# A change to a kernel

A Trainium2 kernel in raw Bass. Each change is traced through the code before it is run; then its result is given, and at the end why.

## The inputs

From the reference program:

~~~python
kernel_name = 'mk_gnn_preln_d4_gnn_r16_819a9d'
~~~

The reference program's inputs, by name, type and shape:

~~~text
x: float32 [6250, 96]
src: int32 [100000]
dst: int32 [100000]
edge_attr_32: float32 [100000, 32]
edge_type_8: int32 [100000]
L0_gnn_We: float32 [32, 96]
L0_gnn_be: float32 [96]
L0_gnn_W1: float32 [96, 96]
L0_gnn_b1: float32 [96]
L0_gnn_W2: float32 [96, 96]
L0_gnn_b2: float32 [96]
L0_gnn_gamma: float32 [96]
L0_gnn_beta: float32 [96]
L1_gnn_t_emb: float32 [1, 384]
L1_gnn_W1: float32 [96, 96]
L1_gnn_b1: float32 [96]
L1_gnn_W2: float32 [96, 96]
L1_gnn_b2: float32 [96]
L1_gnn_We: float32 [384, 96]
L1_gnn_be: float32 [96]
L2_gnn_weights: float32 [2, 8, 8, 12, 12]
L2_gnn_loop_w: float32 [2, 96, 96]
L2_gnn_bias: float32 [2, 96]
~~~

## The kernel

This version passes the check below. Parts that the changes do not touch are left out, as marked.

~~~python
import concourse.bass as bass
from concourse import mybir
from contextlib import ExitStack
F32, I32 = mybir.dt.float32, mybir.dt.int32
F16, BF16, F8 = mybir.dt.float16, mybir.dt.bfloat16, mybir.dt.float8e4
U8, U16 = mybir.dt.uint8, mybir.dt.uint16
ALU, ACT = mybir.AluOpType, mybir.ActivationFunctionType
X = mybir.AxisListType.X
P = 128
N, D, E = 6250, 96, 100000
NB = -(-N // P)
LAST = N - (NB - 1) * P
W = NB * D
ED = 32
RELS, BASES = 8, 8
SUB = D // BASES
# ... lines 17 to 20 left out
EC = E // P
ER = E - EC * P
ECP = EC + 1
# ... lines 24 to 26 left out
MC = 11
MCH = EC // MC
RING_S = 4
assert MCH * MC == EC and MCH % RING_S == RING_S - 1
GT = 8
SLOTS = 4
T = 832
# ... lines 34 to 37 left out
RW = 4 + D
RS = D + 1
SW = 2
BANK = 512
# ... lines 42 to 47 left out
ZEROS = 80
WEIGHTS = 4 + 2 * (BASES + 2) + 4 + 4 + 4 + 2
SB = 7
SG = NB // SB
# ... lines 52 to 61 stand in the diff
PAIRS = 1152
PER_SLOT = 12
PAIR_RING = 12
HERE = 6
IN_FLIGHT = 3
LAG = 2
PHASES = ((4, 192), (8, 576), (12, T))
# ... lines 69 to 82 left out
        self.sem, self.value, self.kept = sem, 0, []
# ... lines 84 to 89 left out
        self.at = self.value
    def leave(self, trips):
        before, per = self.kept.pop()
        self.value = before + per * trips
def build(nc, x, src, dst, edge_attr_32, edge_type_8, L0_gnn_We, L0_gnn_be, L0_gnn_W1, L0_gnn_b1,
# ... lines 95 to 97 left out
    with ctx:
        ctx.enter_context(nc.allow_non_contiguous_dma("small weights, transposed on the way"))
        def sb(name, shape, dt=F32):
            return ctx.enter_context(nc.sbuf_tensor(name, shape, dt))
        def sem(name):
            return ctx.enter_context(nc.semaphore(name))
        rec_dst = nc.dram_tensor("rec_dst", (P * T, RW), I32).ap()
        rec_src = nc.dram_tensor("rec_src", (P * T, SW), I32).ap()
        table = nc.dram_tensor("node_table", (P * NB, D), F32).ap()
# ... lines 107 to 113 stand in the diff
        rec_dst_rows = rec_dst.rearrange("(p t) w -> p (t w)", p=P)
        rec_src_rows = rec_src.rearrange("(p t) w -> p (t w)", p=P)
        xs = sb("x_residual", [P, W])
        h = sb("h", [P, W])
        acc_and_n = sb("edge_sums", [P, NB * RS])
        acc = acc_and_n[:, 0:W]
        tab = sb("own_term", [P, W])
        hT_whole = sb("h_transposed", [P, NB * P])
# ... lines 122 to 132 left out
        def halves(a, lo, n):
            return a[:, lo:lo + (n + 1) // 2].bitcast(BF16)[:, 0:n]
        def work(k, dt=F32):
            whole, k = (tab, k) if k < 6 else (hT_whole, k)
# ... lines 137 to 140 left out
        ints = {"src": work(0, I32), "dst": work(1, I32), "type": work(2, I32)}
        blk = {"src": work(3), "dst": work(4)}
        cum, eq, pos_f = work(5), work(6, I32), work(7)
        zero_row = acc[:, 0:ECP]
# ... lines 145 to 165 stand in the diff
        rec_in = sb("records_in", [P, SLOTS, GT, RW], I32)
        rec_flat = rec_in[:, :, :, :].rearrange("p s t w -> p (s t w)").bitcast(F32)
# ... lines 168 to 177 stand in the diff
        stage_pos = stage_pos_flat[:, 0:RING_S * MC].rearrange("p (s c) -> p s c", s=RING_S)
# ... lines 179 to 224 left out
        before = sb("before", [P, P])
# ... lines 226 to 231 left out
        ident16 = sb("ident_16", [P, P], BF16)
        after = sb("after", [P, 4 * P], BF16)
# ... lines 234 to 239 stand in the diff
        cell_first = sb("cell_first_tile", [NB, SG])
# ... lines 241 to 257 left out
        cols = sb("L0_columns", [D, 4])
        rw = [sb(f"relation_W{i}", [D, RELS * D]) for i in range(2)]
# ... lines 260 to 273 left out
        ends = sb("ends", [P, NB])
# ... lines 275 to 287 left out
        bcol = sb("bcol", [D, 4])
# ... lines 289 to 304 left out
        psum = ctx.enter_context(nc.psum_tensor("bank", [P, 8 * BANK], F32))
        banks = [psum[:, i * BANK:(i + 1) * BANK] for i in range(8)]
# ... lines 307 to 310 left out
        message_bank = psum[:, 6 * BANK:8 * BANK]
        message_sums = message_bank.rearrange("p (i w) -> p i w", w=P)[:, :, 0:RS]
# ... lines 313 to 319 stand in the diff
        x_in = sem("x_in")
# ... lines 321 to 335 left out
        ea_used = sem("ea_used")
        staged = sem("staged")
# ... lines 338 to 361 stand in the diff
        last_scattered = sem("last_scattered")
# ... lines 363 to 415 left out
        mlp_ps2 = sem("mlp_ps2")
# ... lines 417 to 423 stand in the diff
        proj_ps = sem("proj_ps")
# ... lines 425 to 441 left out
        def by_node(s, lo=0, hi=NB):
# ... lines 443 to 460 left out
        def _(sp):
            for name, a in (("dst", dst), ("src", src), ("type", edge_type_8)):
                sp.dma_start(ints[name][:, 0:EC], a[0:EC * P].rearrange("(p c) -> p c", p=P)).then_inc(edges_in, 16)
# ... lines 464 to 470 stand in the diff
            def load_ea(slot, at, read):
                if read is not None:
                    sp.wait_ge(ea_read, read)
                sp.dma_start(ea_in[:, slot, :], ea_cols[:, bass.ds(at, MC * ED)]).then_inc(ea_arrived[slot], 16)
            for n in range(RING_S):
                load_ea(n, n * MC * ED, None)
            for j in range(4):
                sp.dma_start(we_diag[j * ED:(j + 1) * ED, j * D:(j + 1) * D], L0_gnn_We).then_inc(weights_in, 16)
            for l in range(2):
                for b in range(BASES):
                    to = rw[l][b * SUB:(b + 1) * SUB, :].rearrange("i (r c) -> i r c", r=RELS)[:, :, b * SUB:(b + 1) * SUB]
                    sp.dma_start(to, L2_gnn_weights[l, :, b, :, :].rearrange("r i o -> i r o")).then_inc(weights_in, 16)
                sp.dma_start(lw[l][:, :], L2_gnn_loop_w[l, :, :]).then_inc(weights_in, 16)
                sp.dma_start(bias2[:, l, :], L2_gnn_bias[l:l + 1, :].broadcast_to([P, D])).then_inc(weights_in, 16)
            for to, a in ((w1a, L0_gnn_W1), (w2a, L0_gnn_W2), (w1b, L1_gnn_W1), (w2b, L1_gnn_W2)):
                sp.dma_start(to[:, :], a).then_inc(weights_in, 16)
            for j, a in enumerate((L0_gnn_b1, L0_gnn_b2, L0_gnn_gamma, L0_gnn_beta)):
                sp.dma_start(cols[:, j:j + 1], a.rearrange("(p c) -> p c", c=1)).then_inc(weights_in, 16)
            for to, a in ((be_row, L0_gnn_be), (b1_row, L1_gnn_b1), (b2_row, L1_gnn_b2), (be1_row, L1_gnn_be)):
# ... lines 490 to 496 stand in the diff
                sp.dma_start(rec_src_rows[:, k * T:(k + 1) * T], zeros[:, 0:T].bitcast(I32)).then_inc(rec_zero, 16)
            with sp.Fori(0, MCH // RING_S - 1) as i:
# ... lines 499 to 504 left out
            sp.wait_ge(ea_read, MCH - RING_S + 1)
            sp.dma_start(ea_in[0:ER, RING_S - 1, 0:ED], edge_attr_32[EC * P:E, :]).then_inc(ea_arrived[RING_S - 1], 16)
# ... lines 507 to 521 left out
            at = PHASES[0][1]
# ... lines 523 to 593 left out
        def _(pool):
# ... lines 595 to 620 left out
                                 allow_small_or_imprecise_dtypes=True))
# ... lines 622 to 627 stand in the diff
            def scatter_dst(slot, number):
                pool.wait_ge(staged, number)
# ... lines 630 to 633 left out
            pool.wait_ge(rec_zero, 16 * (ZEROS + 2))
# ... lines 635 to 694 left out
        def _(act):
            def std(number, lo=0, hi=NB):
# ... lines 697 to 725 stand in the diff
                nc.scalar.copy(eaT[0:3 * ED, 2 * P:3 * P], edge_T[0:3 * ED, 2 * P:3 * P]).then_inc(ea_kept, 1)
                if scattered_before is not None:
                    act.wait_ge(scattered[slot], scattered_before)
                act.wait_ge(ea_out, n + 1)
                for k in range(3):
                    m = min(4, MC - 4 * k)
                    last = nc.scalar.copy(stage[:, slot, 4 * k:4 * k + m, 4:RW].bitcast(F32),
                                          edge_out[k][:, 0:m * D].rearrange("p (c f) -> p c f", f=D))
                last.then_inc(ea_used, 1)
            def put_together(slot, at_col):
                nc.scalar.copy(stage[:, slot, :, 0:1], srow[:, bass.ds(at_col, MC)].unsqueeze(2))
                nc.scalar.copy(stage[:, slot, :, 1:2], rrow[:, bass.ds(at_col, MC)].unsqueeze(2))
# ... lines 738 to 777 stand in the diff
            act.wait_ge(ea_out, MCH + 1)
            nc.scalar.copy(stage[0:ER, RING_S - 1, 0, 4:RW].bitcast(F32), edge_out[0][0:ER, 0:D])
            nc.scalar.copy(stage[0:ER, RING_S - 1, 0, 0:1], srow[0:ER, EC:ECP])
            nc.scalar.copy(stage[0:ER, RING_S - 1, 0, 1:2], rrow[0:ER, EC:ECP])
            nc.scalar.copy(stage[0:ER, RING_S - 1, 0, 2:3].bitcast(F32), dloc[0:ER, EC:ECP])
            nc.scalar.copy(stage[0:ER, RING_S - 1, 0, 3:4].bitcast(F32), sloc[0:ER, EC:ECP]).then_inc(last_staged, 1)
# ... lines 784 to 791 left out
            def keep_cells(row, parity):
                ends = limits_of(act, cell_ends, row * SG, SG, 1, PAIRS + PAIR_RING)
                for g in range(SG):
                    q = row * SG + g
                    at = 2 * ((parity + g) % IN_FLIGHT)
# ... lines 797 to 817 left out
            def keep_transposed(n):
                for q in range(NT):
                    act.wait_ge(hT_ps, n * NT + q + 1)
                    w = min(4, NB - 4 * q) * P
                    nc.scalar.copy(hT[:, q * BANK:q * BANK + w], tbank[q % 2][0:D, 0:w]).then_inc(hT_sb, 1)
            keep_transposed(0)
            for q in range(NT):
# ... lines 825 to 827 left out
                nc.scalar.activation(hT[:, at_q], part[q % 2][0:D, 0:w], ACT.Relu, bias=cols[:, 0:1]).then_inc(mlp_hid, 1)
                act.wait_ge(mlp_ps2, q + 1)
# ... lines 830 to 836 stand in the diff
                nc.scalar.activation(hT[:, at_q], hT[:, at_q], ACT.Relu, bias=bcol[:, 2:3],
                                     scale=bcol[:, 1:2]).then_inc(bn_out, 1)
# ... lines 839 to 843 left out
            def transform(l):
                std_at = {PARTS[0][0] + 8: 1, PARTS[0][0] + 16: 2}
                for lo, hi in PARTS:
# ... lines 847 to 851 left out
                    for b in range(lo, hi):
# ... lines 853 to 858 left out
                        pair = part if r % 2 else pbank
# ... lines 860 to 941 left out
        def _(pe):
            pe.sem_inc(rows_free, SLOTS * GT)
            pe.wait_ge(consts, CONSTS)
            def edge_product(slot, n, arrived):
                pe.wait_ge(ea_arrived[slot], arrived)
                for k in range(3):
                    m = min(4, MC - 4 * k) * ED
                    last = nc.tensor.transpose(edge_T[0:m, k * P:(k + 1) * P],
                                               ea_in[:, slot, 4 * k * ED:4 * k * ED + m], ident[:, :])
                last.then_inc(ea_read, 1)
            def edge_product_end(n, used):
                pe.wait_ge(ea_kept, n + 1)
                if used is not None:
                    pe.wait_ge(ea_used, used)
                for k in range(3):
                    m = min(4, MC - 4 * k)
                    last = nc.tensor.matmul(edge_out[k][:, 0:m * D], eaT[0:m * ED, k * P:(k + 1) * P],
                                            we_diag[0:m * ED, 0:m * D], start=True, stop=True)
                last.then_inc(ea_out, 1)
            def sort_sums(k):
# ... lines 962 to 968 left out
                for half in range(2):
                    last = nc.tensor.matmul(part[half][0:1, 0:T // 2], ones[0:NB, 0:1],
# ... lines 971 to 980 stand in the diff
                if i >= 2:
                    pe.wait_ge(counted_sb, i - 1)
                for c in range(KC):
                    last = nc.tensor.matmul(count_bank[i % 2][0:NB, c * SG:(c + 1) * SG], of_block[:, i % 2, c, :],
                                            of_group[:, i * KC + c, :], start=True, stop=True)
                last.then_inc(of_block_used, 1)
# ... lines 987 to 1053 stand in the diff
            pe.wait_ge(ea_kept, MCH + 1)
            pe.wait_ge(ea_used, MCH)
            nc.tensor.matmul(edge_out[0][0:ER, 0:D], eaT[0:ED, 0:ER], we_diag[0:ED, 0:D], start=True,
# ... lines 1057 to 1097 left out
            def pair_sums(k0, q, at):
                for k in range(PER_SLOT):
# ... lines 1100 to 1104 left out
                    for j in range(2):
                        last = nc.tensor.matmul(psum[:, bass.ds(at[k] + j * BANK, HALF)], place_oh[i],
                                                code_oh[i][:, j * HALF:(j + 1) * HALF], start=False, stop=True,
                                                skip_group_check=True)
# ... lines 1109 to 1113 left out
            for rounds, _ in PHASES:
                with pe.Fori(0, rounds) as it:
                    for g in range(SLOTS):
                        G = (it + (LAG + at_round)) * SLOTS + g
                        at, q, tiles_at = targets_of(G, True)
# ... lines 1119 to 1213 left out
            with pe.If(over_most == 0):
# ... lines 1215 to 1232 left out
                def turn(row, g):
# ... lines 1234 to 1244 left out
                    if g == SLOTS - 1:
                        pe.wait_ge(turn_kept, row * TURNS + TURNS + 1)
                        pe.sem_inc(begun, 1)
                        for q in range(TURNS):
                            w = min(4, NB - 4 * q) * P
                            last = nc.tensor.matmul(banks[7][0:TURNS, 0:w], count_in_row[:, TURNS - 1 - q:2 * TURNS - 1 - q],
                                                    turn_out[:, 4 * q * P:4 * q * P + w], start=False, stop=True,
                                                    skip_group_check=True)
# ... lines 1253 to 1315 left out
        def _(dve):
            chain = Count(dve_step)
            def then(ins):
                chain.step(ins)
                dve.wait_ge(chain.sem, chain.value)
            V = nc.vector
# ... lines 1322 to 1328 stand in the diff
            V.memset(minus_one[:, :], -1.0)
            V.memset(cell_zero[:, :], 0.0)
            V.memset(pair_w[:, 0, :], 1.0)
            V.memset(pair_w[:, 1, :], -float(SG - 1))
            V.memset(count_in_row[:, 0:TURNS - 1], 0.0)
# ... lines 1334 to 1341 stand in the diff
                chain.value = chain.value + hi - lo
# ... lines 1343 to 1351 left out
            def inverse_std(number, lo=0, hi=NB):
                dve.wait_ge(std_out, number)
# ... lines 1354 to 1362 left out
            def places_and_blocks(key, loc, row):
                then(V.memset(blk[key][:, EC:ECP], 2.0 * NB))
                then(V.memset(loc[:, EC:ECP], 0.0))
                for lo, hi, n in ((0, EC, P), (EC, ECP, ER)):
# ... lines 1367 to 1371 left out
                    if row is not None:
                        then(V.scalar_tensor_tensor(row[0:n, lo:hi], low[0:n, lo:hi], float(NB), high[0:n, lo:hi],
# ... lines 1374 to 1379 stand in the diff
            dve.sem_inc(blocks_ready, 1)
# ... lines 1381 to 1409 left out
            then(V.tensor_tensor(totT[:, :], endT[:, :], totT[:, :], ALU.subtract))
            then(V.tensor_scalar(totT[:, :], totT[:, :], float(P), None, ALU.mult))
            then(V.tensor_scalar(cell_end[:, :], cell_end[:, :], totT[:, 0:1], None, ALU.add))
# ... lines 1413 to 1443 stand in the diff
                then(V.tensor_scalar(tiles_dst[:, :], tiles_dst[:, :], float(NB), None, ALU.add))
                for half in range(2):
                    lo = PADT + half * (T // 2)
                    then(V.tensor_scalar(tiles_dst[0:1, lo:lo + T // 2], part[half][0:1, 0:T // 2], float(NB - 1), None, ALU.min))
                dve.sem_inc(tiles_known, 1)
            def sort(key):
# ... lines 1450 to 1476 left out
                then(V.tensor_scalar(low, low, P - 1, None, ALU.bitwise_and))
# ... lines 1478 to 1497 stand in the diff
            then(V.tensor_scalar(cell_i[:, :], cell_i[:, :], 7, None, ALU.logical_shift_right))
# ... lines 1499 to 1521 left out
            for i in range(3):
# ... lines 1523 to 1539 left out
                number = pair_cell.rearrange("a (s k) -> a s k", k=PER_SLOT)
# ... lines 1541 to 1618 left out
            for g in range(SLOTS):
                G = (LAG - 1) * SLOTS + g
# ... lines 1621 to 1625 left out
            for n, (rounds, hi) in enumerate(PHASES):
# ... lines 1627 to 1631 left out
                with dve.Fori(0, rounds) as it:
                    for g in range(SLOTS):
                        G = (it + (LAG + at_round)) * SLOTS + g
# ... lines 1635 to 1676 left out
            for q in range(NT):
                w = min(P * 4, N - q * BANK)
                dve.wait_ge(mlp_out, q + 1)
                V.bn_stats(bstats[:, q, :], hT[:, q * BANK:q * BANK + w]).then_inc(dve_step, 1)
# ... lines 1681 to 1683 left out
            V.tensor_scalar(bcol[:, 0:1], bmv[:, 1:2], 1e-5, None, ALU.add).then_inc(bn_in, 1)
            dve.wait_ge(bn_std, 1)
# ... lines 1686 to 1692 stand in the diff
                a = blocks(xs, q)
# ... lines 1694 to 1949 left out
~~~

## The check

Each version is built for the chip and then run in the instruction-level simulator with its race detector on. The run must end, and the outputs must be finite and agree with the reference within bounds. A version can fail by a data race, a semaphore race, a deadlock, NaN or inf, wrong values, a read of memory that it has not written, or a refusal by the build. The simulator fills memory that was never written with NaN and refuses most reads of bytes that still belong to an earlier tile.

## Change 1, to the kernel above

~~~diff
--- before.py
+++ after.py
@@ -52,10 +52,17 @@
 KC = 34
 KN = ECP // KC
 assert KN * KC == ECP and KN % 2 == 1
-QC = 4 * MC
-QN = EC // QC
-QL = ECP - QN * QC
-assert QN == 17 and QL == 3 * MC + 1 and QC * SG <= 512
+QC = 44
+QCHUNKS = -(-ECP // QC)
+CHUNK = tuple(min(QC, ECP - i * QC) for i in range(QCHUNKS))
+PAIR_COLS = ECP // 2
+ODD = 64
+KEYS = ODD + NB
+WIDE_END = 4 * SG
+HERE_PAIRS = 330
+KEY_BUFS, SAME_BUFS = 3, 4
+assert ECP % 2 == 0 and all(c % 2 == 0 for c in CHUNK) and NB <= ODD and HERE_PAIRS % (QC // 2) == 0
+assert QC // 4 * WIDE_END <= 512 and QC % 4 == 0
 assert SG * SB == NB and SG == 7
 GC = SB * P
 CELLS = NB * SG
@@ -107,7 +114,7 @@
         table_rel = nc.dram_tensor("relation_table", (P * NB * RELS, D), F32).ap()
         table_rows = table.rearrange("(p b) f -> p (b f)", p=P)
         table_rel_rows = table_rel.rearrange("(p b r) f -> p b (r f)", p=P, b=NB)
-        block_dram = nc.dram_tensor("target_blocks", (SG * P, P), BF16).ap()
+        block_dram = nc.dram_tensor("target_blocks", (ECP, P), BF16).ap()
         counts = nc.dram_tensor("edge_counts", (SG, P, NB * GC), U8).ap()
         counts_T = nc.dram_tensor("edge_counts_T", (SG, P, NB * GC), U8).ap()
         cell_dram = nc.dram_tensor("pairs_at_cell_end", (NB, SG), I32).ap()
@@ -145,21 +152,34 @@
         blk_d, blk_s, grp = halves(tab, 4301, ECP), halves(tab, ECP, ECP), halves(tab, ECP + 391, ECP)
         of_group = halves(tab, 2 * ECP, ECP * SG).rearrange("p (c g) -> p c g", g=SG)
         assert 2 * ECP + ECP * SG // 2 <= 4301 and 4301 + ECP // 2 <= W and 391 * 2 == ECP
+        STAGE = 4736
+        stage_room = sb("staged_records", [P, STAGE])
         rows = sb("rows", [P, SLOTS, GT, RS])
         flat = rows[:, :, :, :].rearrange("p s t w -> p (s t w)")
         low, high = flat[:, 0:ECP].bitcast(I32), flat[:, ECP:2 * ECP].bitcast(I32)
         low_t, high_t = hT_whole[:, 0:ECP].bitcast(I32), hT_whole[:, ECP:2 * ECP].bitcast(I32)
         cell_counts = hT_whole[0:NB, 0:SG * ECP].rearrange("p (g c) -> p g c", g=SG)
-        ends_hi = halves(acc, 0, SG * ECP)[0:NB, :].rearrange("p (g c) -> p g c", g=SG)
-        ends_lo = halves(flat, 0, SG * ECP)[0:NB, :].rearrange("p (g c) -> p g c", g=SG)
-        block_T = halves(hT_whole, 0, QC * P)
-        same = [halves(hT_whole, QC * P // 2 + i * BANK // 2, BANK) for i in range(3)]
-        at_sel = QC * P // 2 + 3 * BANK // 2
-        picked = hT_whole[:, at_sel:at_sel + QC * SG].rearrange("p (c g) -> p c g", g=SG)
-        place_f = hT_whole[:, at_sel + QC * SG:at_sel + QC * (SG + 1)]
-        place_i = hT_whole[:, at_sel + QC * (SG + 1):at_sel + QC * (SG + 2)].bitcast(I32)
-        place_h = hT_whole[:, at_sel + QC * (SG + 2):at_sel + QC * (SG + 3)].bitcast(I32)
-        assert SG * ECP <= NB * P and at_sel + QC * (SG + 3) <= NB * P
+        counts_pairs = hT_whole[:, 0:SG * ECP].rearrange("p (g q e) -> p g q e", g=SG, e=2)
+        ends_here = acc[:, 0:HERE_PAIRS * WIDE_END // 2]
+        ends_there = flat[:, 0:(PAIR_COLS - HERE_PAIRS) * WIDE_END // 2]
+        pair_ends = [(0, HERE_PAIRS, halves(ends_here, 0, HERE_PAIRS * WIDE_END)
+                      .rearrange("p (q e h g) -> p q e h g", e=2, h=2, g=SG)),
+                     (HERE_PAIRS, PAIR_COLS, halves(ends_there, 0, (PAIR_COLS - HERE_PAIRS) * WIDE_END)
+                      .rearrange("p (q e h g) -> p q e h g", e=2, h=2, g=SG))]
+        same = [halves(hT_whole, i * BANK // 2, BANK) for i in range(SAME_BUFS)]
+        at_sel = SAME_BUFS * BANK // 2
+        picked = hT_whole[:, at_sel:at_sel + 2 * QC * SG].rearrange("p (c h g) -> p c h g", h=2, g=SG)
+        at_place = at_sel + 2 * QC * SG
+        place_f = hT_whole[:, at_place:at_place + QC]
+        place_i = hT_whole[:, at_place + QC:at_place + 2 * QC].bitcast(I32)
+        place_h = hT_whole[:, at_place + 2 * QC:at_place + 3 * QC].bitcast(I32)
+        at_keys = at_place + 3 * QC
+        KEY_ROOM = QC // 2 * P * 3 // 2
+        key_room = [h[:, 0:KEY_ROOM], stage_room[:, 0:KEY_ROOM], hT_whole[:, at_keys:at_keys + KEY_ROOM]]
+        key_pair = [halves(a, 0, QC // 2 * P)[0:KEYS, :] for a in key_room]
+        key_each = [halves(a, QC // 2 * P // 2, QC * P)[0:KEYS, :].rearrange("p (q e n) -> p q e n", e=2, n=P)
+                    for a in key_room]
+        assert SG * ECP <= NB * P and at_keys + KEY_ROOM <= NB * P and KEY_ROOM <= W and len(key_room) == KEY_BUFS
         onehot = sb("onehot", [P, 2, GT * P])
         degree_rows = onehot[0:TURNS, 0, 0:BANK]
         idx_st = sb("staged_rows", [P, SLOTS, GT], I32)
@@ -168,10 +188,10 @@
         ea_in = rec_flat[:, 0:RING_S * MC * ED].rearrange("p (s w) -> p s w", s=RING_S)
         ZW = RW * T // ZEROS
         zeros = rec_flat[:, RING_S * MC * ED:RING_S * MC * ED + ZW]
-        block_rows = halves(rec_flat, RING_S * MC * ED + ZW, SG * P)
-        assert ZW * ZEROS == RW * T and ZW >= ECP and RING_S * MC * ED + ZW + SG * P // 2 <= SLOTS * GT * RW
-        STAGE = 4736
-        stage_flat = sb("staged_records", [P, STAGE])
+        BT = -(-PAIR_COLS // P)
+        block_rows = halves(rec_flat, RING_S * MC * ED + ZW, 2 * BT * P)
+        assert ZW * ZEROS == RW * T and ZW >= ECP and RING_S * MC * ED + ZW + BT * P <= SLOTS * GT * RW
+        stage_flat = stage_room
         stage = stage_flat[:, 0:RING_S * MC * RW].bitcast(I32).rearrange("p (s c w) -> p s c w", s=RING_S, c=MC)
         stage_src = stage_flat[:, 0:2 * CH * SW].bitcast(I32).rearrange("p (s c w) -> p s c w", s=2, c=CH)
         stage_pos_flat = sb("staged_record_rows", [P, 2 * CH], I32)
@@ -234,6 +254,7 @@
         blk_no = sb("block_numbers", [P, NB], BF16)
         grp_no = sb("group_numbers", [P, SG], BF16)
         part_no = sb("partition_number", [P, 1])
+        key_no = sb("key_of_partition", [P, 1])
         cell_tot = sb("cell_total", [NB, SG])
         cell_end = sb("cell_end", [NB, SG])
         cell_zero = sb("cell_zero", [NB, SG])
@@ -313,7 +334,10 @@
         assert GT * P == 2 * BANK and RS <= P and CELLS + 1 < 512 and IN_FLIGHT <= 4 and 2 * PER_SLOT <= 24 and 3 * GT <= 24
         def tile_sum(g, j):
             return wide[2 * (g % 2) + j // 4][:, (j % 4) * D:(j % 4 + 1) * D]
-        count_bank, same_bank, place_bank = banks[0:2], banks[0:2], banks[7]
+        count_bank, same_bank, place_banks = banks[0:2], banks[0:4], (psum[:, 4 * BANK:6 * BANK], psum[:, 6 * BANK:8 * BANK])
+        HALF_CHUNK = QC // 2
+        def place_bank(i, c):
+            return place_banks[i % 2][:, (c // HALF_CHUNK) * BANK + c % HALF_CHUNK * (2 * SG):][:, 0:2 * SG]
         edge_T, edge_out = banks[6], (banks[4], banks[5], banks[3])
         consts = sem("consts")
         edges_in = sem("edges_in")
@@ -338,24 +362,23 @@
         scattered = [sem(f"scattered{i}") for i in range(RING_S)]
         edges_again = sem("edges_again")
         edges_set = sem("edges_set")
-        zeros_made = sem("zeros_made")
         blocks_ready = sem("blocks_ready")
         blocks_ps = sem("blocks_ps")
         blocks_sb = sem("blocks_sb")
         blocks_out = sem("blocks_out")
-        block_row_in = sem("block_row_in")
+        block_row_in = [sem(f"block_row_in{i}") for i in range(KEY_BUFS)]
         of_block_ready = sem("of_block_ready")
         of_block_used = sem("of_block_used")
         counted_sb = sem("counted_sb")
         ends_ready = sem("ends_ready")
-        ends_hi_ready = sem("ends_hi_ready")
+        ends_kept = sem("ends_kept")
+        keys_zero = sem("keys_zero")
         ends_lo_ready = sem("ends_lo_ready")
         block_T_ready = sem("block_T_ready")
         same_ps = sem("same_ps")
         same_sb = sem("same_sb")
         places_ps = sem("places_ps")
         rows_made = sem("rows_made")
-        sums_zero = sem("sums_zero")
         s_staged = sem("s_staged")
         s_scattered = [sem(f"s_scattered{i}") for i in range(2)]
         last_staged = sem("last_staged")
@@ -417,7 +440,6 @@
         mlp_out = sem("mlp_out")
         bn_in = sem("bn_in")
         bn_std = sem("bn_std")
-        bn_ready = sem("bn_ready")
         bn_out = sem("bn_out")
         back_ps = sem("back_ps")
         back_used = sem("back_used")
@@ -464,7 +486,7 @@
             sp.wait_ge(edges_set, 1)
             for name, a in (("dst", dst), ("src", src), ("type", edge_type_8)):
                 sp.dma_start(ints[name][0:ER, EC:ECP], a[EC * P:E].rearrange("(p c) -> p c", c=1)).then_inc(edges_in, 16)
-            sp.wait_ge(memset_done, 1)
+            sp.wait_ge(memset_done, 2)
             sp.dma_start(blocks(xs)[:, 0:NB - 1, :], x[0:(NB - 1) * P, :].rearrange("(b p) f -> p b f", p=P)).then_inc(x_in, 16)
             sp.dma_start(blocks(xs)[0:LAST, NB - 1, :], x[(NB - 1) * P:N, :]).then_inc(x_in, 16)
             ea_cols = edge_attr_32[0:EC * P, :].rearrange("(p c) f -> p (c f)", p=P)
@@ -490,7 +512,7 @@
                 sp.dma_start(to[:, :], a.rearrange("(a f) -> a f", a=1).broadcast_to([P, D])).then_inc(weights_in, 16)
             sp.dma_start(we1[:, :, :], L1_gnn_We.rearrange("(c p) f -> p c f", p=P)).then_inc(weights_in, 16)
             sp.dma_start(t_col[:, :], L1_gnn_t_emb.rearrange("a (c p) -> p (a c)", p=P)).then_inc(weights_in, 16)
-            sp.wait_ge(zeros_made, 1)
+            sp.wait_ge(memset_done, 2)
             for k in range(ZEROS):
                 sp.dma_start(rec_dst_rows[:, k * ZW:(k + 1) * ZW], zeros.bitcast(I32)).then_inc(rec_zero, 16)
             for k in range(2):
@@ -622,6 +644,12 @@
             const(nc.gpsimd.iota(col_no[:, :], pattern=[[1, GC]], base=0, channel_multiplier=0,
                                  allow_small_or_imprecise_dtypes=True))
             assert made == CONSTS
+            nc.gpsimd.memset(key_room[1], 0.0)
+            nc.gpsimd.memset(key_room[0], 0.0)
+            nc.gpsimd.memset(ends_here, 0.0)
+            nc.gpsimd.memset(ends_there, 0.0).then_inc(keys_zero, 1)
+            pool.wait_ge(ends_lo_ready, 2 * len(pair_ends))
+            nc.gpsimd.memset(key_room[2], 0.0).then_inc(keys_zero, 1)
             def begin():
                 pool.sem_inc(begun, 1)
             at = bass.IndirectOffsetOnAxis
@@ -697,29 +725,54 @@
                 act.wait_ge(std_in, number)
                 nc.scalar.sqrt(rstd[:, lo:hi], rstd[:, lo:hi]).then_inc(std_out, 1)
             act.wait_ge(blocks_ps, 1)
-            nc.scalar.copy(block_rows[:, 0:BANK], edge_out[0][:, :])
-            nc.scalar.copy(block_rows[:, BANK:6 * P], edge_out[1][:, 0:2 * P])
-            nc.scalar.copy(block_rows[0:ECP - 6 * P, 6 * P:SG * P], edge_out[1][0:ECP - 6 * P, 2 * P:3 * P]).then_inc(blocks_sb, 1)
+            whole = PAIR_COLS // P * P
+            left = PAIR_COLS - whole
+            for e in range(2):
+                at_e = e * BT * P
+                nc.scalar.copy(block_rows[:, at_e:at_e + whole], edge_out[e][:, 0:whole])
+                last = nc.scalar.copy(block_rows[0:left, at_e + whole:at_e + BT * P], edge_out[e][0:left, whole:BT * P])
+            last.then_inc(blocks_sb, 1)
             act.wait_ge(blocks_sb, 1)
-            act.dma_start(block_dram[0:6 * P, :].rearrange("(j c) p -> c j p", j=6),
-                          block_rows[:, 0:6 * P].rearrange("c (j p) -> c j p", j=6)).then_inc(blocks_out, 16)
-            act.dma_start(block_dram[6 * P:ECP, :], block_rows[0:ECP - 6 * P, 6 * P:SG * P]).then_inc(blocks_out, 16)
+            for e in range(2):
+                at_e = e * BT * P
+                act.dma_start(block_dram[e * PAIR_COLS:e * PAIR_COLS + whole, :].rearrange("(j c) p -> c j p", c=P),
+                              block_rows[:, at_e:at_e + whole].rearrange("c (j p) -> c j p", p=P)).then_inc(blocks_out, 16)
+                act.dma_start(block_dram[e * PAIR_COLS + whole:(e + 1) * PAIR_COLS, :],
+                              block_rows[0:left, at_e + whole:at_e + BT * P]).then_inc(blocks_out, 16)
             for i in range(KN):
                 act.wait_ge(of_block_used, i + 1)
                 nc.scalar.copy(cell_counts[:, :, i * KC:(i + 1) * KC],
                                count_bank[i % 2][0:NB, 0:KC * SG].rearrange("p (c g) -> p g c", g=SG)).then_inc(counted_sb, 1)
+            def load_blocks(i):
+                q0, n = i * (QC // 2), CHUNK[i] // 2
+                for e in range(2):
+                    first = e * PAIR_COLS + q0
+                    act.dma_start(key_pair[i % KEY_BUFS][e * ODD:e * ODD + NB, 0:n * P],
+                                  block_dram[first:first + n, :].rearrange("(a c) p -> a (c p)", a=1)
+                                  .broadcast_to([NB, n * P])).then_inc(block_row_in[i % KEY_BUFS], 16)
+            act.wait_ge(keys_zero, 1)
+            act.wait_ge(blocks_out, 64)
+            load_blocks(0)
+            load_blocks(1)
             for g in range(SG):
                 act.wait_ge(ends_ready, g + 1)
-                nc.scalar.activation(ends_hi[:, g, :], cell_counts[:, g, :], ACT.Identity, scale=-1.0).then_inc(ends_hi_ready, 1)
-            def load_blocks(c0, n):
-                act.dma_start(block_T[0:NB, 0:n * P], block_dram[c0:c0 + n, :].rearrange("(a c) p -> a (c p)", a=1)
-                              .broadcast_to([NB, n * P])).then_inc(block_row_in, 16)
-            def keep_same(at, columns):
-                for j in range(-(-columns // 4)):
-                    w = min(4, columns - 4 * j) * P
-                    act.wait_ge(same_ps, at + j + 1)
-                    nc.scalar.activation(same[(j) % 3][:, 0:w], same_bank[j % 2][:, 0:w], ACT.Relu,
+                nc.scalar.copy(counts_pairs[ODD:KEYS, g, :, :], counts_pairs[0:NB, g, :, :]).then_inc(ends_kept, 1)
+            act.wait_ge(ends_kept, SG)
+            for lo, hi, pe_ in pair_ends:
+                for e in range(2):
+                    on = slice(e * ODD, e * ODD + NB)
+                    nc.scalar.activation(pe_[on, :, e, 0, :], counts_pairs[on, :, lo:hi, e].rearrange("p g q -> p q g"),
+                                         ACT.Identity, scale=-1.0).then_inc(ends_kept, 1)
+            def keep_same(i):
+                for j in range(-(-CHUNK[i] // 4)):
+                    n = i * (QC // 4) + j
+                    w = min(4, CHUNK[i] - 4 * j) * P
+                    act.wait_ge(same_ps, n + 1)
+                    nc.scalar.activation(same[n % SAME_BUFS][:, 0:w], same_bank[n % SAME_BUFS][:, 0:w], ACT.Relu,
                                          bias=minus_one[:, 0:1]).then_inc(same_sb, 1)
+                    if j == 2 and i >= 1 and i - 1 + KEY_BUFS < QCHUNKS:
+                        act.wait_ge(places_ps, i)
+                        load_blocks(i - 1 + KEY_BUFS)
             def keep_edges(slot, n, scattered_before=None):
                 act.wait_ge(ea_read, n + 1)
                 nc.scalar.copy(eaT[:, 0:2 * P], edge_T[:, 0:2 * P])
@@ -738,40 +791,18 @@
                 nc.scalar.copy(stage[:, slot, :, 2:3].bitcast(F32), dloc[:, bass.ds(at_col, MC)].unsqueeze(2))
                 nc.scalar.copy(stage[:, slot, :, 3:4].bitcast(F32), sloc[:, bass.ds(at_col, MC)].unsqueeze(2))
                 nc.scalar.copy(stage_pos[:, slot, :], record_row[:, bass.ds(at_col, MC)]).then_inc(staged, 1)
-            act.wait_ge(memset_done, 1)
-            act.wait_ge(blocks_out, 32)
-            act.wait_ge(ends_lo_ready, SG)
-            load_blocks(0, QC)
-            keep_edges(0, 0)
-            keep_edges(1, 1)
-            keep_same(0, QC)
-            act.wait_ge(places_ps, 1)
-            load_blocks(QC, QC)
-            keep_edges(2, 2)
-            keep_edges(3, 3)
-            act.wait_ge(rows_made, 1)
-            for n in range(RING_S):
-                put_together(n, n * MC)
-            keep_same(MC, QC)
-            act.wait_ge(places_ps, 2)
-            load_blocks(2 * QC, QC)
-            std(1)
-            def body(s, next_columns, after_columns):
-                keep_same((s + 1) * MC, next_columns)
-                act.wait_ge(places_ps, s + 2)
-                if after_columns:
-                    load_blocks((s + 2) * QC, after_columns)
-                act.wait_ge(rows_made, s + 1)
-                for slot in range(RING_S):
-                    keep_edges(slot, RING_S * s + slot, s * (16 * MC))
-                    put_together(slot, (RING_S * s + slot) * MC)
-            for s in range(1, QN):
-                body(s, QC if s < QN - 1 else QL, QC if s < QN - 2 else QL if s < QN - 1 else None)
-            act.wait_ge(rows_made, QN + 1)
-            for slot in range(MCH % RING_S):
-                n = MCH - MCH % RING_S + slot
-                keep_edges(slot, n, MCH // RING_S * (16 * MC))
-                put_together(slot, n * MC)
+            act.wait_ge(memset_done, 2)
+            act.wait_ge(ends_lo_ready, 2 * len(pair_ends))
+            act.wait_ge(keys_zero, 2)
+            load_blocks(2)
+            for i in range(QCHUNKS):
+                keep_same(i)
+            act.wait_ge(rows_made, QCHUNKS)
+            for n in range(MCH):
+                keep_edges(n % RING_S, n, n // RING_S * (16 * MC) if n >= RING_S else None)
+                put_together(n % RING_S, n * MC)
+                if n == 0:
+                    std(1)
             act.wait_ge(ea_read, MCH + 1)
             nc.scalar.copy(eaT[0:ED, 0:ER], edge_T[0:ED, 0:ER]).then_inc(ea_kept, 1)
             act.wait_ge(scattered[RING_S - 1], 16 * MC * (MCH // RING_S))
@@ -830,7 +861,7 @@
                 nc.scalar.activation(hT[:, at_q], part[2 + q % 2][0:D, 0:w], ACT.Identity, bias=cols[:, 1:2]).then_inc(mlp_out, 1)
             act.wait_ge(bn_in, 1)
             nc.scalar.sqrt(bcol[:, 0:1], bcol[:, 0:1]).then_inc(bn_std, 1)
-            act.wait_ge(bn_ready, 1)
+            act.wait_ge(bn_in, 2)
             for q in range(NT):
                 w = min(4, NB - 4 * q) * P
                 at_q = slice(q * BANK, q * BANK + w)
@@ -971,10 +1002,12 @@
                                             tile_ge[:, half * (T // 2):(half + 1) * (T // 2)], start=True, stop=True)
                 last.then_inc(off_ready, 1)
             pe.wait_ge(blocks_ready, 1)
-            for j in range(SG):
-                m = min(P, ECP - j * P)
-                last = nc.tensor.matmul(edge_out[j // 4][0:m, (j % 4) * P:(j % 4 + 1) * P], blk_d[:, j * P:j * P + m],
-                                        ident16[:, :], start=True, stop=True)
+            by_parity = blk_d.rearrange("p (q e) -> p e q", e=2)
+            for e in range(2):
+                for j in range(BT):
+                    m = min(P, PAIR_COLS - j * P)
+                    last = nc.tensor.matmul(edge_out[e][0:m, j * P:(j + 1) * P], by_parity[:, e, j * P:j * P + m],
+                                            ident16[:, :], start=True, stop=True)
             last.then_inc(blocks_ps, 1)
             for i in range(KN):
                 pe.wait_ge(of_block_ready, i + 1)
@@ -987,67 +1020,61 @@
             pe.wait_ge(tilesT_ready, 1)
             nc.tensor.matmul(tbank[1][0:NB, 0:1], upto[:, :], totT[:, :], start=True, stop=True).then_inc(endT_ready, 1)
             pe.wait_ge(weights_in, 16 * WEIGHTS)
-            def find_places(number, columns):
-                groups = -(-columns // 4)
-                pe.wait_ge(block_T_ready, number + 1)
-                def compare(j):
-                    w = min(4, columns - 4 * j)
-                    if j >= 2:
-                        pe.wait_ge(same_sb, number * MC + j - 1)
-                    bank = same_bank[j % 2]
-                    nc.tensor.matmul(bank[:, 0:w * P], ident16[:, :], after[:, 0:w * P], start=True, stop=False,
-                                     skip_group_check=True)
-                    for k in range(w):
-                        a = block_T[0:NB, (4 * j + k) * P:(4 * j + k + 1) * P]
-                        last = nc.tensor.matmul(bank[:, k * P:(k + 1) * P], a, a, start=False, stop=True,
+            groups = [(i, j) for i in range(QCHUNKS) for j in range(-(-CHUNK[i] // 4))]
+            def compare(n):
+                i, j = groups[n]
+                w = min(4, CHUNK[i] - 4 * j)
+                if j == 0:
+                    pe.wait_ge(block_T_ready, i + 1)
+                if n >= SAME_BUFS:
+                    pe.wait_ge(same_sb, n - SAME_BUFS + 1)
+                bank = same_bank[n % SAME_BUFS]
+                nc.tensor.matmul(bank[:, 0:w * P], ident16[:, :], after[:, 0:w * P], start=True, stop=False,
+                                 skip_group_check=True)
+                for k in range(w // 2):
+                    q = 2 * j + k
+                    last = nc.tensor.matmul(bank[:, 2 * k * P:2 * (k + 1) * P], key_pair[i % KEY_BUFS][:, q * P:(q + 1) * P],
+                                            key_each[i % KEY_BUFS][:, q, :, :].rearrange("p e n -> p (e n)"), start=False, stop=True,
+                                            skip_group_check=True)
+                last.then_inc(same_ps, 1)
+            def look_up(n):
+                i, j = groups[n]
+                if j == 0 and i >= 2:
+                    pe.wait_ge(rows_made, i - 1)
+                pe.wait_ge(same_sb, n + 1)
+                for k in range(min(4, CHUNK[i] - 4 * j) // 2):
+                    q = 2 * j + k
+                    lo, _, ends = pair_ends[0 if i * (QC // 2) + q < HERE_PAIRS else 1]
+                    to = place_bank(i, 2 * q)
+                    both = place_banks[i % 2][:, (2 * q // HALF_CHUNK) * BANK + 2 * q % HALF_CHUNK * (2 * SG):][:, 0:WIDE_END]
+                    nc.tensor.matmul(both, key_pair[i % KEY_BUFS][:, q * P:(q + 1) * P],
+                                     ends[0:KEYS, i * (QC // 2) + q - lo, :, :, :].rearrange("p e h g -> p (e h g)"),
+                                     start=True, stop=False, skip_group_check=True)
+                    for e in range(2):
+                        last = nc.tensor.matmul(place_bank(i, 2 * q + e)[:, 0:SG],
+                                                same[n % SAME_BUFS][:, (2 * k + e) * P:(2 * k + e + 1) * P],
+                                                of_group[:, i * QC + 2 * q + e, :], start=False, stop=True,
                                                 skip_group_check=True)
-                    last.then_inc(same_ps, 1)
-                compare(0)
-                compare(1)
-                if number:
-                    pe.wait_ge(rows_made, number)
-                for j in range(groups):
-                    pe.wait_ge(same_sb, number * MC + j + 1)
-                    for k in range(min(4, columns - 4 * j)):
-                        c = 4 * j + k
-                        to = place_bank[:, c * SG:(c + 1) * SG]
-                        nc.tensor.matmul(to, same[j % 3][:, k * P:(k + 1) * P],
-                                         of_group[:, number * QC + c, :], start=True, stop=False)
-                        a = block_T[0:NB, c * P:(c + 1) * P]
-                        nc.tensor.matmul(to, a, ends_hi[:, :, number * QC + c], start=False, stop=False)
-                        last = nc.tensor.matmul(to, a, ends_lo[:, :, number * QC + c], start=False,
-                                                stop=True)
-                    if j + 2 < groups:
-                        compare(j + 2)
-                last.then_inc(places_ps, 1)
+                if j == -(-CHUNK[i] // 4) - 1:
+                    last.then_inc(places_ps, 1)
+            for n in range(SAME_BUFS):
+                compare(n)
+            for n in range(len(groups)):
+                look_up(n)
+                if n + SAME_BUFS < len(groups):
+                    compare(n + SAME_BUFS)
+            pe.wait_ge(rows_made, QCHUNKS)
             edge_product(0, 0, 16)
             edge_product_end(0, None)
-            edge_product(1, 1, 16)
-            edge_product_end(1, 1)
-            find_places(0, QC)
-            pe.wait_ge(ea_used, 2)
+            pe.wait_ge(ea_used, 1)
             pe.wait_ge(ge_ready, 1)
             for half in range(2):
                 last = nc.tensor.matmul(part[half][0:1, 0:T // 2], ones[0:NB, 0:1],
                                         tile_ge[:, half * (T // 2):(half + 1) * (T // 2)], start=True, stop=True)
             last.then_inc(off_ready, 1)
             pe.wait_ge(tiles_known, 1)
-            edge_product(2, 2, 16)
-            edge_product_end(2, 2)
-            edge_product(3, 3, 16)
-            edge_product_end(3, 3)
-            find_places(1, QC)
-            def body(s, next_columns):
-                find_places(s + 1, next_columns)
-                for slot in range(RING_S):
-                    n = RING_S * s + slot
-                    edge_product(slot, n, (s + 1) * 16)
-                    edge_product_end(n, n)
-            for s in range(1, QN):
-                body(s, QC if s < QN - 1 else QL)
-            for slot in range(MCH % RING_S):
-                n = MCH - MCH % RING_S + slot
-                edge_product(slot, n, (MCH // RING_S + 1) * 16)
+            for n in range(1, MCH):
+                edge_product(n % RING_S, n, (n // RING_S + 1) * 16)
                 edge_product_end(n, n)
             pe.wait_ge(ea_arrived[RING_S - 1], (MCH // RING_S + 1) * 16)
             nc.tensor.transpose(edge_T[0:ED, 0:ER], ea_in[0:ER, RING_S - 1, 0:ED], ident[0:ER, 0:ER]).then_inc(ea_read, 1)
@@ -1322,7 +1349,7 @@
             V.memset(ints["dst"][:, EC:ECP], 2 * NB * P)
             V.memset(ints["src"][:, EC:ECP], 2 * NB * P)
             V.memset(ints["type"][:, EC:ECP], 0).then_inc(edges_set, 1)
-            V.memset(zeros, 0.0).then_inc(zeros_made, 1)
+            V.memset(zeros, 0.0).then_inc(memset_done, 1)
             V.memset(xs[:, (NB - 1) * D:W], 0.0)
             V.memset(we_diag[:, :], 0.0)
             V.memset(minus[:, :], -float(MOST))
@@ -1334,8 +1361,7 @@
             V.memset(count_in_row[:, TURNS:2 * TURNS - 1], 0.0)
             V.memset(count_in_row[:, TURNS - 1:TURNS], 1.0)
             V.memset(rw[0][:, :], 0.0)
-            V.memset(rw[1][:, :], 0.0)
-            V.memset(stage_flat[:, 0:2 * RELS * D], 0.0).then_inc(memset_done, 1)
+            V.memset(rw[1][:, :], 0.0).then_inc(memset_done, 1)
             def node_stats(lo=0, hi=NB):
                 for b in range(lo, hi):
                     V.bn_stats(stats[:, b, :], xs[:, b * D:(b + 1) * D]).then_inc(dve_step, 1)
@@ -1374,6 +1400,8 @@
                                                     ALU.mult, ALU.add))
             dve.wait_ge(consts, CONSTS)
             then(V.tensor_copy(ident16[:, :], ident[:, :]))
+            then(V.tensor_scalar(key_no[:, :], part_no[:, :], float(ODD), -float(ODD), ALU.is_ge, ALU.mult))
+            then(V.tensor_tensor(key_no[:, :], key_no[:, :], part_no[:, :], ALU.add))
             dve.wait_ge(edges_in, 16 * 6)
             then(V.tensor_scalar(high_t, ints["dst"], 7, None, ALU.logical_shift_right))
             then(V.tensor_copy(blk_d, high_t))
@@ -1413,31 +1441,46 @@
             for g in range(SG):
                 V.tensor_tensor_scan(cell_counts[:, g, :], cell_counts[:, g, :], zeros[0:NB, 0:ECP],
                                      cell_end[:, g:g + 1], ALU.add, ALU.add).then_inc(ends_ready, 1)
-            for g in range(SG):
-                dve.wait_ge(ends_hi_ready, g + 1)
-                V.scalar_tensor_tensor(ends_lo[:, g, :], cell_counts[:, g, :], -1.0, ends_hi[:, g, :], ALU.mult,
-                                       ALU.subtract).then_inc(ends_lo_ready, 1)
-            dve.wait_ge(ends_lo_ready, SG)
-            def block_columns(number, columns):
-                dve.wait_ge(block_row_in, 16 * (number + 1))
-                V.tensor_scalar(block_T[0:NB, 0:columns * P], block_T[0:NB, 0:columns * P], part_no[0:NB, 0:1], None,
+            for n, (lo, hi, ends_) in enumerate(pair_ends):
+                for e in range(2):
+                    on = slice(e * ODD, e * ODD + NB)
+                    dve.wait_ge(ends_kept, SG + 2 * n + e + 1)
+                    V.scalar_tensor_tensor(ends_[on, :, e, 1, :], counts_pairs[on, :, lo:hi, e].rearrange("p g q -> p q g"),
+                                           -1.0, ends_[on, :, e, 0, :], ALU.mult, ALU.subtract).then_inc(ends_lo_ready, 1)
+            dve.wait_ge(ends_lo_ready, 2 * len(pair_ends))
+            def block_columns(i):
+                n = CHUNK[i] // 2
+                pair, each = key_pair[i % KEY_BUFS], key_each[i % KEY_BUFS]
+                dve.wait_ge(block_row_in[i % KEY_BUFS], 32 * (i // KEY_BUFS + 1))
+                for e in range(2):
+                    on = slice(e * ODD, e * ODD + NB)
+                    V.tensor_scalar(each[on, 0:n, e, :], pair[on, 0:n * P].rearrange("p (q n) -> p q n", n=P),
+                                    key_no[on, 0:1], None, ALU.is_equal)
+                V.tensor_scalar(pair[:, 0:n * P], pair[:, 0:n * P], key_no[0:KEYS, 0:1], None,
                                 ALU.is_equal).then_inc(block_T_ready, 1)
-            def record_rows(number, columns, c0):
-                n = columns
-                dve.wait_ge(places_ps, number + 1)
-                then(V.tensor_tensor(picked[:, 0:n, :], place_bank[:, 0:n * SG].rearrange("p (c g) -> p c g", g=SG),
-                                     of_group[:, c0:c0 + n, :], ALU.mult))
-                then(V.tensor_reduce(place_f[:, 0:n], picked[:, 0:n, :], X, ALU.add))
+            def record_rows(i):
+                n, c0 = CHUNK[i], i * QC
+                dve.wait_ge(places_ps, i + 1)
+                for half in range(2):
+                    lo, hi = half * HALF_CHUNK, min(n, (half + 1) * HALF_CHUNK)
+                    at_half = place_banks[i % 2][:, half * BANK:half * BANK + (hi - lo) * 2 * SG]
+                    last = V.tensor_tensor(picked[:, lo:hi, :, :], at_half.rearrange("p (c h g) -> p c h g", h=2, g=SG),
+                                           of_group[:, c0 + lo:c0 + hi, :].unsqueeze(2).broadcast_to([P, hi - lo, 2, SG]), ALU.mult)
+                then(last)
+                then(V.tensor_reduce(place_f[:, 0:n], picked[:, 0:n, :, :].rearrange("p c h g -> p c (h g)"), X, ALU.add))
                 then(V.tensor_scalar(place_i[:, 0:n], place_f[:, 0:n], -1.0, -1.0, ALU.mult, ALU.add))
                 then(V.tensor_scalar(place_h[:, 0:n], place_i[:, 0:n], 7, None, ALU.logical_shift_right))
                 then(V.tensor_scalar(place_i[:, 0:n], place_i[:, 0:n], P - 1, None, ALU.bitwise_and))
                 V.scalar_tensor_tensor(record_row[:, c0:c0 + n], place_i[:, 0:n], float(T), place_h[:, 0:n], ALU.mult,
                                        ALU.add).then_inc(rows_made, 1)
-            block_columns(0, QC)
+            for i in range(KEY_BUFS):
+                block_columns(i)
             then(V.tensor_scalar(tile_ge[:, :], tile_no[:, :], endT[:, 0:1], None, ALU.is_ge))
             dve.sem_inc(ge_ready, 1)
-            record_rows(0, QC, 0)
-            block_columns(1, QC)
+            for i in range(QCHUNKS):
+                record_rows(i)
+                if i + KEY_BUFS < QCHUNKS:
+                    block_columns(i + KEY_BUFS)
             def block_of_tiles(number):
                 dve.wait_ge(off_ready, number)
                 then(V.memset(tiles_dst[:, :].bitcast(F32), 0.0))
@@ -1478,20 +1521,12 @@
                 V.scalar_tensor_tensor(record_row[:, :], low, float(T), high, ALU.mult, ALU.add).then_inc(pos_ready, 1)
                 dve.wait_ge(pos_ready, 1)
             block_of_tiles(1)
-            record_rows(1, QC, QC)
-            block_columns(2, QC)
             dve.wait_ge(x_in, 32)
             norm(1, h)
             dve.wait_ge(weights_in, 16 * WEIGHTS)
             for c in range(3):
                 then(V.tensor_copy(t_rep[:, c, :], t_col[:, c:c + 1].broadcast_to([P, P])))
-            def body(s, next_columns, after_columns):
-                record_rows(s + 1, next_columns, (s + 1) * QC)
-                if after_columns:
-                    block_columns(s + 2, after_columns)
-            for s in range(1, QN):
-                body(s, QC if s < QN - 1 else QL, QC if s < QN - 2 else QL if s < QN - 1 else None)
-            V.memset(rows[:, :, :, D:RS], 1.0).then_inc(sums_zero, 1)
+            then(V.memset(rows[:, :, :, D:RS], 1.0))
             V.tensor_tensor(blocks(tab), blocks(h), by_feature(be_row[:, :], NB), ALU.add).then_inc(table_ready, 1)
             dve.wait_ge(last_staged, 1)
             then(V.tensor_copy(cell_i[:, :], cell_end[:, :]))
@@ -1686,7 +1721,7 @@
             then(V.reciprocal(bcol[:, 3:4], bcol[:, 0:1]))
             then(V.tensor_tensor(bcol[:, 1:2], bcol[:, 3:4], cols[:, 2:3], ALU.mult))
             then(V.tensor_tensor(bcol[:, 3:4], bmv[:, 0:1], bcol[:, 1:2], ALU.mult))
-            V.tensor_tensor(bcol[:, 2:3], cols[:, 3:4], bcol[:, 3:4], ALU.subtract).then_inc(bn_ready, 1)
+            V.tensor_tensor(bcol[:, 2:3], cols[:, 3:4], bcol[:, 3:4], ALU.subtract).then_inc(bn_in, 1)
             for q in range(NQ):
                 n = min(CB, NB - CB * q)
                 dve.wait_ge(back_ps, q + 1)
~~~

### Trace

1. Hunks in order.
 - Constants: QC=44, ECP=782, QCHUNKS=18, last CHUNK 34, PAIR_COLS=391, KEYS=113, WIDE_END=28, HERE_PAIRS=330.
 - `block_dram` becomes (782,128).
 - Views: `ends_here` in acc, `ends_there` in `flat`; `key_room` in h, `stage_room` and hT_whole; `same` has four buffers.
 - `block_rows` grows; `key_no` is new.
 - PSUM: same on banks 0-3, places on 4-5 and 6-7.
 - Semaphores: four names go, `ends_kept` and `keys_zero` come, `block_row_in` becomes three.
 - SP waits `memset_done` 2; the Pool gains five memsets.
 - ACT, PE and DVE loops are rewritten; edge products move behind all places; `bn_ready` folds into `bn_in`.

2. Sizes. at_sel=1024, at_place=1024+616=1640, at_keys=1772, KEY_ROOM=22*128*3/2=4224, end 5996 against 6272. `ends_here` is 330*14=4620 of W=4704. `ends_there` is 61*14=854 words of `flat` (3104). `block_rows` ends at 1408+1040+512=2960 of 3200. All fit.

3. Block rows. BT=4, whole=384, left=7. PE writes `edge_out[e]` at j*128, at most 512 fp32, one bank for each e. Four DMAs give 64, and ACT waits `blocks_out` 64. Chunk i reads rows e*391+22i onward. The two layouts agree.

4. Rows 49..63 of the contraction. Are they written? The Pool zeroes all of `key_room`; the DMAs fill 0..48 and 64..112. The in-place compare runs over 113 rows; at rows 49..63 `key_no` is 49..63 and the data is 0, so the result is 0. In `key_each`, the blocks of the other parity keep the memset zero. `ends` there is zero too. No NaN enters.

5. Place sums. The `both` matmul has start=True over 28 columns, then two start=False matmuls on [0:7] of each parity. By the Trainium skill's PSUM page, the start flag clears bits over the whole bank and keeps data; each pair finishes before the next clears, so nothing is lost. Half-chunks of 22 columns are 308 words, so no pair crosses a bank. The h=0 and h=1 parts add up in `picked`, reduced over (h g): the old sum.

6. Buffer reuse. compare(n) waits `same_sb` n-3, the release of bank n%4. `same[n%4]` is rewritten after `same_ps` n+1, and look_up(n-4) precedes compare(n) on PE. For i=2, look_up waits `rows_made` 1 before banks 4-5 return. load_blocks(3) waits `places_ps` 1, and block_columns(3) waits 32*2 on buffer 0. Each buffer has its own semaphore, with one pair of DMAs outstanding. Last chunk: nine groups, j=8 has w=2. Holds.

7. Can it lock up? ACT at chunk i, j=2 waits `places_ps` i. PE reaches look_up(11i-1) after compare(11i+2), which needs `block_T_ready` i+1; chunk i was loaded in keep_same(i-2) and compared after record_rows(i-3). At the start, ACT waits `keys_zero` 2, the Pool waits `ends_lo_ready` 4, and DVE reaches 4 through `ends_kept` 7+4. After the places, `off_ready` needs `ea_used` 1, which ACT gives at n=0 before `std(1)`. No cycle.

8. Reuse of hT_whole. `key_room[2]`, `same` and `picked` overlie `counts_pairs`. ACT's reads precede the fourth `ends_lo_ready`, and DVE's reads complete with it. Pool memset, ACT load and keep_same all wait for 4. Ordered.

9. Later owners of h and stage. `norm(1, h)` follows all record_rows; put_together and keep_edges wait `rows_made` 18; PE's last reads precede `places_ps` 18. Ordered. Edge products use banks 3-6 after `rows_made` 18, so DVE's reads of the place banks are over.

10. Operands. The `scalar_tensor_tensor` inputs both start at partition 0 or both at 64, so the quadrant rule is met. Pool touches SBUF only. In record_rows one of two tensor inputs is PSUM, which is legal.

11. The early Pool memsets: what orders them against earlier users? `nc.gpsimd.memset(ends_there, 0.0).then_inc(keys_zero, 1)` follows the iotas with no printed wait. `ends_there` is flat[:, 0:854]. The unchanged line `low, high = flat[:, 0:ECP].bitcast(I32), flat[:, ECP:2 * ECP].bitcast(I32)` puts low at 0..781 and high at 782..1563. All of low and the first 72 words of high lie under the memset.

12. Does DVE use low and high in that window? `places_and_blocks` reads `low[0:n, lo:hi]` and `high[0:n, lo:hi]` for the row numbers. Its def, two memsets and loop header are printed without a local low or high; its five inner lines are left out, and so are its calls. srow, rrow, dloc and sloc are read in put_together after `rows_made` 18. From the scans to the last record_rows the DVE code is printed and has no such call, and there `flat` holds ends. The calls therefore most plausibly stand in the left-out lines after `dve.sem_inc(blocks_ready, 1)`, before the scans, though a rebound name is not excluded.

13. Is there an order by another path? DVE waits `consts`, whose increments come from Pool instructions before the memsets, so that wait does not cover them. Only ACT waits `keys_zero` 1, after its last `counted_sb`. DVE hears from ACT after that point first through `ends_kept`, past the scans. In the other direction, the Pool first waits on DVE at `ends_lo_ready`, after the memset. Nothing orders the Pool write of flat[:, 0:854] with DVE's low and high. In the old code DVE alone wrote ends_lo there, so program order on one engine served; that protection went with the move to the Pool.

14. The other memsets. acc, h and stage have no printed user in that window; `zero_row` in acc is named but its use is left out.

15. `memset_done` now counts 2, both from DVE, and SP waits 2. `bn_in` 1 then 2 alternate with `bn_std`. Both close.

16. Weighing. Arithmetic, ring waits, PSUM use and progress all hold. The open fault is the Pool memset of `ends_there` over the low and high scratch. It rests on calls in unprinted lines, but the printed names point there. The forecast is a data race on `flat`; if those calls use other scratch, the version should pass.

Verdict before the run: it fails with a data race (chance of passing: 42 in 100).

### Result

The version failed with a data race.

~~~text
RaceCondition: Single-core race (core 0)
WRITE(h) without proper synchronization with prior op READ(h) which is DVE instruction #78, but this WRITE is only synchronized with DVE instructions through #77.
Prior Instruction I-20124 : DVE TensorScalarPtr wait:S[block_row_in0]>=32 out=[dt.bfloat16@h_set+2816:[[9408, 49], [256, 22], [1, 128]]] in=[dt.bfloat16@h_set:[[9408, 49], [1, 2816]], dt.float32@key_of_partition_set:[[1, 49], [1, 1]]] op0=AluOpType.is_equal reverse0=False op1=AluOpType.bypass reverse1=False apply_transpose=False is_tensor_scalar_addr=False is_scalar_tensor_tensor=False is_tensor_tensor_scan=False negate_second_output=False 
Current Instruction I-20126 : DVE TensorScalarPtr out=[dt.bfloat16@h_set:[[9408, 113], [1, 2816]]] in=[dt.bfloat16@h_set:[[9408, 113], [1, 2816]], dt.float32@key_of_partition_set:[[1, 113], [1, 1]]] op0=AluOpType.is_equal reverse0=False op1=AluOpType.bypass reverse1=False apply_transpose=False is_tensor_scalar_addr=False is_scalar_tensor_tensor=False is_tensor_tensor_scan=False negate_second_output=False  update:S[block_T_ready]++1
~~~

## Why change 1 failed

Another version passed the same check. Against the failing version:

~~~diff
--- before.py
+++ after.py
@@ -1454,8 +1454,9 @@
                 dve.wait_ge(block_row_in[i % KEY_BUFS], 32 * (i // KEY_BUFS + 1))
                 for e in range(2):
                     on = slice(e * ODD, e * ODD + NB)
-                    V.tensor_scalar(each[on, 0:n, e, :], pair[on, 0:n * P].rearrange("p (q n) -> p q n", n=P),
-                                    key_no[on, 0:1], None, ALU.is_equal)
+                    last = V.tensor_scalar(each[on, 0:n, e, :], pair[on, 0:n * P].rearrange("p (q n) -> p q n", n=P),
+                                           key_no[on, 0:1], None, ALU.is_equal)
+                then(last)
                 V.tensor_scalar(pair[:, 0:n * P], pair[:, 0:n * P], key_no[0:KEYS, 0:1], None,
                                 ALU.is_equal).then_inc(block_T_ready, 1)
             def record_rows(i):
~~~

`block_columns` compares each chunk twice out of place and then once in place. The two first `V.tensor_scalar` calls read `pair[on, 0:n * P]` (rows 0..48, then 64..112) into `each`. The third call then overwrites `pair[:, 0:n * P]` over all 113 rows. None of the reads carried an increment that DVE waited for.

The message names chunk 0. I-20124 reads `h_set` on 49 partitions, 2816 columns (22*128), and writes at `h_set+2816`. I-20126 writes those 2816 columns on 113 partitions. The read is DVE instruction #78; the write is synchronized only through #77. The checker, by this message, does not accept program order on DVE for a write after a read.

In the earlier kernel the in-place compare followed only a wait on the DMA, with no other DVE read of the chunk in `block_columns`.

The repair names the second read `last` and adds `then(last)`, which steps `dve_step` and waits. VectorE is strict FIFO by a skill page, so the wait covers both reads: a real ordering, not a silencing.

On a chip, the skill's held-instruction model makes I-20126 wait anyway. The read before it starts at partition 64, quadrant 2, and I-20126 starts at quadrant 0, so it starts after earlier Vector instructions finish. By that model only the checker objects; not run on a chip.

The trace in hindsight. The outcome was reached by a wrong cause: steps 11 to 13 blamed the Pool memset of `ends_there` against `low` and `high`. The message names two DVE instructions on `h`. The memset stands in the passing version, which raised no race there, so that doubt is settled for the simulator. Step 12 rested on left-out calls ("most plausibly"), and step 14 leaves the use of `zero_row` open.

Step 16 is false where it says "if those calls use other scratch, the version should pass": the race in `block_columns` remained regardless. Step 13 is also false where it says of the old code that "program order on one engine served": by the message the checker does not accept program order on DVE, so an order there had to come from completion waits such as those of `then`. Step 4 reached the deciding line, "The in-place compare runs over 113 rows", but tested only its values, not its order against the two reads just before it. The progress and PSUM doubts of steps 5 to 8 are settled by the passing version, for the simulator only.

To carry over. When an in-place DVE instruction gains DVE reads of the same buffer just before it, check for a completion wait between the last read and the overwrite. The checker can report the write after the read even on one engine.
